# A change to a kernel

A Trainium2 kernel in raw Bass. Each change is traced through the code before it is run; then its result is given, and at the end why.

## The inputs

From the reference program:

~~~python
kernel_name = 'mk_seq_preln_d1_jaxref_r4_0c29ff'
_drawn_inputs = setup_inputs
def setup_inputs(seed: int=0):
    np.random.seed(seed)
    _w = jnp.asarray
    def _L0_attn_setup():
        import jax, jax.numpy as jnp
        import numpy as np
        B, S, D = (2, 512, 512)
        H, HD = (16, 128)
        RD = 64
        ND = HD - RD
        KVR, QR = (128, 256)
        BASE = 10000.0
        NEG = -1e+30
        def _apply_rope(t):
            half = RD // 2
            seq = t.shape[2]
            inv_freq = 1.0 / BASE ** (jnp.arange(half, dtype=jnp.float32) / half)
            ang = jnp.arange(seq, dtype=jnp.float32)[:, None] * inv_freq
            cos, sin = (jnp.cos(ang), jnp.sin(ang))
            t1, t2 = (t[..., :half], t[..., half:])
            return jnp.concatenate([t1 * cos - t2 * sin, t1 * sin + t2 * cos], axis=-1)
        key = jax.random.key(seed)
        ks = jax.random.split(key, 9)
        def w(k, shape):
            return jax.random.normal(k, shape, jnp.float32) * shape[0] ** (-0.5)
        return {'x': jax.random.normal(ks[0], (B, S, D), jnp.float32), 'Wq_down': w(ks[1], (D, QR)), 'Wq_up': w(ks[2], (QR, H * ND)), 'Wq_rope': w(ks[3], (QR, H * RD)), 'Wkv_down': w(ks[4], (D, KVR)), 'Wk_up': w(ks[5], (KVR, H * ND)), 'Wk_rope': w(ks[6], (D, H * RD)), 'Wv_up': w(ks[7], (KVR, H * HD)), 'Wo': w(ks[8], (H * HD, D))}
    _L0_attn_in = _L0_attn_setup()
    def _L0_ffn_setup():
        import jax, jax.numpy as jnp
        import numpy as np
        D_MODEL = 512
        D_EXPERT = 2048
        EPS = 1e-08
        def ternary_quant(w):
            scale = jnp.mean(jnp.abs(w)) + EPS
            q = jnp.clip(jnp.round(w / scale), -1.0, 1.0) * scale
            return w + jax.lax.stop_gradient(q - w)
        key = jax.random.key(seed)
        k_x, k_up, k_gate, k_down = jax.random.split(key, 4)
        std_in = 1.0 / np.sqrt(D_MODEL)
        std_exp = 1.0 / np.sqrt(D_EXPERT)
        return {'x': jax.random.normal(k_x, (4, 512, D_MODEL), dtype=jnp.float32), 'W_up': jax.random.normal(k_up, (D_EXPERT, D_MODEL), dtype=jnp.float32) * std_in, 'W_gate': jax.random.normal(k_gate, (D_EXPERT, D_MODEL), dtype=jnp.float32) * std_in, 'W_down': jax.random.normal(k_down, (D_MODEL, D_EXPERT), dtype=jnp.float32) * std_exp}
    _L0_ffn_in = _L0_ffn_setup()
    _d = {'L0_attn_x': _L0_attn_in['x'], 'L0_attn_Wq_down': _L0_attn_in['Wq_down'], 'L0_attn_Wq_up': _L0_attn_in['Wq_up'], 'L0_attn_Wq_rope': _L0_attn_in['Wq_rope'], 'L0_attn_Wkv_down': _L0_attn_in['Wkv_down'], 'L0_attn_Wk_up': _L0_attn_in['Wk_up'], 'L0_attn_Wk_rope': _L0_attn_in['Wk_rope'], 'L0_attn_Wv_up': _L0_attn_in['Wv_up'], 'L0_attn_Wo': _L0_attn_in['Wo'], 'L0_ffn_W_up': _L0_ffn_in['W_up'], 'L0_ffn_W_gate': _L0_ffn_in['W_gate'], 'L0_ffn_W_down': _L0_ffn_in['W_down']}
    _x0 = _d['L0_attn_x']
    _d['L0_attn_x'] = jax.random.normal(jax.random.fold_in(jax.random.key(seed), 1), (1, 2048, 512), dtype=_x0.dtype)
    del _x0
    return _d
def setup_inputs(seed=0):
    import zlib
    import numpy as np
    out = dict(_drawn_inputs(seed))
    spreads = {}
    factors = {}
    for name, (base, spread) in spreads.items():
        noise = np.random.default_rng([zlib.crc32(name.encode()), seed]).standard_normal(out[name].shape)
        drawn = base * np.exp(spread * noise) if base else spread * noise
        out[name] = jnp.asarray(drawn.astype(out[name].dtype))
    for name, factor in factors.items():
        out[name] = (out[name] * factor).astype(out[name].dtype)
    return out
~~~

## The kernel

This version passes the check below. Parts that the changes do not touch are left out, as marked.

~~~python
from contextlib import ExitStack
import numpy as np
import concourse.bass as bass
from concourse import mybir
ALU = mybir.AluOpType
ACT = mybir.ActivationFunctionType
AX_X = mybir.AxisListType.X
F32 = mybir.dt.float32
F32R = mybir.dt.float32r
BF16 = mybir.dt.bfloat16
P = 128
LN_EPS = 1e-5
QUANT_EPS = 1e-8
NEG = -1e30
ROPE_BASE = 10000.0
T, D = 2048, 512
H, HD, RD = 16, 128, 64
# ... lines 18 to 23 left out
NT = T // P
CH = 512
NC = T // CH
TC = CH // P
PAIRS = H // 2
SCALE = float(HD) ** -0.5
def parts(hi, lo):
    return ((hi, hi), (hi, lo), (lo, hi))
# ... lines 32 to 34 left out
def load_pair_weights(sp, hbm, pair_w, pair, loaded):
    cols = bass.ds(pair * P, P)
    for name, s0, k in (("Wq_rope", ROT_Q, KQ), ("Wk_rope", ROT_K, KD), ("Wq_up", PLAIN_Q, KQ), ("Wk_up", PLAIN_K, 1)):
        sp.dma_start(pair_w["raw"][:, s0:s0 + k, :],
                     hbm[name].rearrange("(k p) n -> p k n", p=P)[:, :, cols]).then_inc(loaded, 16)
def pair_views(pair_w, j):
    raw, (hi, lo) = pair_w["raw"], pair_w["split"][j]
    views = []
    for f in range(2):
        put = [z[:, 0:PLAIN_Q, :].rearrange("p k (f h r) -> p k f h r", h=2, f=2)[:, :, f] for z in (hi, lo)]
        views.append((raw[:, 0:PLAIN_Q, :].rearrange("p k (h f r) -> p k f h r", h=2, f=2)[:, :, f], *put))
    views.append(tuple(z[:, PLAIN_Q:NSL, :] for z in (raw, hi, lo)))
    return views
def latents(nc, hbm, keep, pair_w, xT, qlatT, kvT):
    ident, kv = keep["ident"], keep["kv"]
# ... lines 50 to 53 left out
    with ExitStack() as ctx:
        def sb(name, shape, dt=F32):
            return ctx.enter_context(nc.sbuf_tensor(name, shape, dt))
        def sem(name):
            return ctx.enter_context(nc.semaphore(name))
        x = sb("x", [P, NT, D])
        w_raw = sb("wlat_raw", [P, KD, QR + KVR])
        w = [sb(f"wlat_{n}", [P, KD, QR + KVR], F32R) for n in ("hi", "lo")]
# ... lines 62 to 65 left out
        ps = ctx.enter_context(nc.psum_tensor("ps_lat", [P, 8, CH], F32))
# ... lines 67 to 89 left out
        def lat(dst, m, c):
            cols = slice(c * CH, (c + 1) * CH)
            return qlatT[dst][:, m, cols] if m < KQ else kvT[dst][:, cols]
        def lat_scale(m):
            return SCALE if m < KQ else 1.0
        block = ctx.enter_context(nc.Block())
        @block.sync
        def _(sp):
            for c in range(NC):
                rows = slice(TC * c, TC * (c + 1))
                sp.dma_start(x[:, rows, :], hbm["x"].rearrange("(t p) d -> p t d", p=P)[:, rows, :]
                             ).then_inc(x_loaded[c], 16)
                if c == 0:
                    sp.dma_start(w_raw[:, :, 0:QR],
                                 hbm["Wq_down"].rearrange("(k p) n -> p k n", p=P)).then_inc(wlat_loaded, 16)
                    sp.dma_start(w_raw[:, :, QR:QR + KVR],
                                 hbm["Wkv_down"].rearrange("(k p) n -> p k n", p=P)).then_inc(wlat_loaded, 16)
                    sp.dma_start(ident[:], hbm["ident"]).then_inc(ident_loaded, 16)
            load_pair_weights(sp, hbm, pair_w, 0, pair_loaded)
# ... lines 109 to 156 left out
        def _(pool):
# ... lines 158 to 165 left out
            for raw, hi, lo in pair_views(pair_w, 0):
                nc.gpsimd.tensor_tensor(lo, raw, hi.bitcast(F32), ALU.subtract)
        @block.scalar
        def _(act):
# ... lines 170 to 173 left out
            for c in range(AHEAD):
                root(c)
                if c == 0:
                    act.wait_ge(wlat_loaded, 32)
                    nc.scalar.copy(w[0][:], w_raw[:]).then_inc(wlat_hi_ready, 1)
            for c in range(NC + 2):
                for i in range(TC):
                    if c < NC:
                        t = TC * c + i
                        act.wait_ge(xt_ready, t + 1)
                        nc.scalar.copy(xT[0][:, :, t * P:(t + 1) * P],
# ... lines 185 to 189 left out
                if c >= 2:
                    act.wait_ge(kv_hi_turned, c - 1)
                    nc.scalar.copy(kv[0][:, TC * (c - 2):TC * (c - 1), :],
# ... lines 193 to 195 left out
                if c == SPLIT_AT:
                    act.wait_ge(pair_loaded, 16 * PAIR_LOADS)
                    for n, (raw, hi, _lo) in enumerate(pair_views(pair_w, 0)):
                        last = nc.scalar.copy(hi, raw)
                    last.then_inc(pair_hi_ready, 1)
        @block.tensor
        def _(pe):
            pe.wait_ge(ident_loaded, 16)
            for c in range(NC + 2):
                for i in range(TC):
                    if c < NC:
# ... lines 207 to 210 left out
                        for k in range(KD):
                            last = nc.tensor.transpose(ps[:, t % 2, k * P:(k + 1) * P],
                                                       x[:, t, k * P:(k + 1) * P], ident[:, :])
                        last.then_inc(xt_ready, 1)
                    if 1 <= c <= NC and i < NL:
# ... lines 216 to 222 left out
                        for k in range(KD):
                            for a, b in parts(0, 1):
                                last = nc.tensor.matmul(ps[:, LAT0 + i, :], w[a][:, k, i * P:(i + 1) * P],
# ... lines 226 to 228 left out
                        last.then_inc(lat_ready, 1)
                if c >= 2:
                    pe.wait_ge(lat_lo_ready, NL * (c - 1))
                    for part, done, copied in ((0, kv_hi_turned, kv_hi_copied), (1, kv_lo_turned, kv_lo_copied)):
                        if c > 2:
                            pe.wait_ge(copied, c - 2)
                        for q in range(TC):
                            t = TC * (c - 2) + q
                            last = nc.tensor.transpose(ps[:, KV0 + part, q * P:(q + 1) * P],
                                                       kvT[part][:, t * P:(t + 1) * P].bitcast(F32), ident[:, :])
                        last.then_inc(done, 1)
def heads_inputs(nc, hbm, keep, pair_w, xT, qlatT, kvT):
    ident = keep["ident"]
# ... lines 242 to 245 left out
    with ExitStack() as ctx:
        def sb(name, shape, dt=F32):
            return ctx.enter_context(nc.sbuf_tensor(name, shape, dt))
        def sem(name):
            return ctx.enter_context(nc.semaphore(name))
        cos, sin = sb("cos", [P, T]), sb("sin", [P, T])
        w = pair_w["split"]
        wv_raw = sb("wv_raw", [P, 2, P])
        wvT = [sb(f"wvT_{n}", [P, 2, P], F32R) for n in ("hi", "lo")]
        wo_raw = sb("wo_raw", [P, 2, D])
        wo = [sb(f"wo_{n}", [P, 2, D], F32R) for n in ("hi", "lo")]
        wvo_out = sb("wvo_out", [P, 2, D])
# ... lines 258 to 261 left out
        ps = ctx.enter_context(nc.psum_tensor("ps_proj", [P, 8, CH], F32))
# ... lines 263 to 287 left out
        def load_weights(sp, pair):
            heads = bass.ds(pair * 2, 2)
            load_pair_weights(sp, hbm, pair_w, pair, w_loaded)
            sp.dma_start(wv_raw[:], hbm["Wv_up"].rearrange("p (h n) -> p h n", n=P)[:, heads, :]
                         ).then_inc(w_loaded, 16)
            sp.dma_start(wo_raw[:], hbm["Wo"].rearrange("(h p) n -> p h n", p=P)[:, heads, :]
                         ).then_inc(w_loaded, 16)
        def split_hi(j):
            for raw, hi, _lo in pair_views(pair_w, j):
                last = nc.scalar.copy(hi, raw)
            last.then_inc(w_hi_ready, 1)
        def split_lo(j):
            for raw, hi, lo in pair_views(pair_w, j):
                last = nc.gpsimd.tensor_tensor(lo, raw, hi.bitcast(F32), ALU.subtract)
            last.then_inc(w_lo_ready, 1)
        block = ctx.enter_context(nc.Block())
        @block.sync
        def _(sp):
            sp.dma_start(cos[:], hbm["cos"]).then_inc(tables_loaded, 16)
            sp.dma_start(sin[:], hbm["sin"]).then_inc(tables_loaded, 16)
            with sp.Fori(0, PAIRS // 2) as i:
                for j in range(2):
                    pair = 2 * i + j
                    following = sp.snap((pair + 1) % PAIRS)
                    for c in range(NC):
                        toks = slice(c * CH, (c + 1) * CH)
                        for g in range(2):
                            sp.wait_ge(rot_done, PER_PAIR * j + 2 * c + g + 1)
                            sp.dma_start(hbm["rotT"][ROT[g][0], bass.ds(pair, 1), :, toks],
                                         rot_out[:, g, :]).then_inc(rot_stored[g], 16)
                        for g in range(2):
                            sp.wait_ge(plain_done, PER_PAIR * j + 2 * c + g + 1)
                            sp.dma_start(hbm["plainT"][PLAIN[g][0], bass.ds(pair, 1), :, toks],
# ... lines 321 to 324 left out
                    sp.dma_start(hbm["wvo"].rearrange("(h p) n -> p h n", p=P)[:, bass.ds(2 * following, 2), :],
# ... lines 326 to 330 left out
        def _(act):
            for s in (*plain_stored, wvo_stored):
                act.sem_inc(s, 16)
            with act.Fori(0, PAIRS // 2) as i:
                for j in range(2):
                    for c in range(NC):
                        if c == NC - 1:
                            act.wait_ge(wv_turned, j + 1)
                            nc.scalar.copy(wvT[0][:], ps[:, WV_BANK, 0:2 * P].rearrange("p (h n) -> p h n", h=2)
                                           ).then_inc(wv_hi_ready, 1)
                        for g in range(2):
# ... lines 342 to 344 left out
                            nc.scalar.copy(plain_out[:, g, :], ps[:, PLAIN0 + g, :]).then_inc(plain_taken, 1)
# ... lines 346 to 348 left out
                        if c == 1:
# ... lines 350 to 352 left out
                            nc.scalar.copy(wo[0][:], wo_raw[:]).then_inc(wo_hi_ready, 1)
# ... lines 354 to 356 left out
                    nc.scalar.copy(wvo_out[:], ps[:, WVO0:WVO0 + 2, :]).then_inc(wvo_copied, 1)
# ... lines 358 to 418 left out
        def _(pe):
# ... lines 420 to 422 left out
            with pe.Fori(0, PAIRS // 2) as i:
                for j in range(2):
# ... lines 425 to 434 left out
                    for c in range(NC):
                        toks = slice(c * CH, (c + 1) * CH)
                        if c == NC - 1:
                            pe.wait_ge(wv_landed, j + 1)
                            for h in range(2):
                                last = nc.tensor.transpose(ps[:, WV_BANK, h * P:(h + 1) * P],
                                                           wv_raw[:, h, :], ident[:, :])
                            last.then_inc(wv_turned, 1)
# ... lines 443 to 452 left out
                    for h in range(2):
                        for n, (a, b) in enumerate(parts(0, 1)):
                            last = nc.tensor.matmul(ps[:, WVO0 + h, :], wvT[a][:, h, :], wo[b][:, h, :],
                                                    start=(n == 0), stop=(n == 2))
                    last.then_inc(wvo_ready, 1)
                pe.sem_inc(w_lo_ready, -2)
                pe.sem_inc(wv_landed, -2)
                pe.sem_inc(rot_bank_free, -2 * PER_PAIR)
                pe.sem_inc(plain_bank_free, -2 * PER_PAIR)
                pe.sem_inc(wv_lo_ready, -2)
QCH = 256
TPU = QCH // P
UPH = T // QCH
UNITS = 2 * UPH
PIECE = CH
# ... lines 468 to 476 stand in the diff
    in_turn = {}
    for u in range(UNITS):
        n = u % UPH + 1
        for s in range(n):
            in_turn.setdefault(2 * u + 3 + (s >= (n + 1) // 2), []).append(first[u] + s)
    plan = []
    scored = softened = 0
    def soften(softmax, count):
        nonlocal softened
        for _ in range(min(count, len(softmax))):
            plan.append(softmax.pop(0))
            softened += 1
    for g in range(TPU * UNITS + 5):
        todo = in_turn.get(g, [])
# ... lines 491 to 500 stand in the diff
        for p in range(len(score)):
            leaves = max(scored + p - RING + 1 - softened, 0)
            at.append(min(max(at[-1] + 1 if at else 0, leaves + 1 if leaves else 0), len(todo)))
        def score_next(k):
            nonlocal scored
            while score and at[0] <= k:
                soften(softmax, scored - RING + 1 - softened)
                plan.append(score.pop(0))
                at.pop(0)
                scored += 1
        if todo and todo[0] in first:
            score_next(0)
            plan.append(("turn", todo[0], *steps[todo[0]]))
            at = [max(x - 1, 0) for x in at]
        for k, n in enumerate(todo + [None]):
            if n is not None and n + 1 < len(steps) and n + 1 not in first:
                plan.append(("turn", n + 1, *steps[n + 1]))
            soften(softmax, 1)
# ... lines 519 to 521 left out
            if n is not None:
                plan.append(("values", n, *steps[n]))
            if out:
                plan.append(out.pop(0))
            if n is not None and (n + 1 == len(steps) or n + 1 in first):
                plan.append(("sums", steps[n][0]))
        soften(softmax, len(softmax))
        j, c = divmod(g // TPU, UPH)
        k = TPU * (c - 3) + g % TPU
        if j < 2 and 0 <= k < SPLITS:
            plan.append(("split", j, k))
    return plan
# ... lines 534 to 540 stand in the diff
    with ExitStack() as ctx:
        def sb(name, shape, dt=F32):
            return ctx.enter_context(nc.sbuf_tensor(name, shape, dt))
        def sem(name):
            return ctx.enter_context(nc.semaphore(name))
        k_raw, q_raw, w_raw = sb("k_raw", [P, T]), sb("q_raw", [P, T]), sb("wvo_raw", [P, D])
        k = [[sb(f"k_{n}{j}", [P, T], F32R) for n in ("hi", "lo")] for j in range(2)]
# ... lines 548 to 569 stand in the diff
        first_split = sem("first_split")
        raw_free = sem("raw_free")
        split_hi_ready = sem("split_hi_ready")
        split_ready = sem("split_ready")
        scores_ready = sem("scores_ready")
        max_done = sem("max_done")
        bias_ready = sem("bias_ready")
        exp_done = sem("exp_done")
        turn_ready = sem("turn_ready")
        turned_hi_ready = sem("turned_hi_ready")
        turned_hi_told = sem("turned_hi_told")
        turned_lo_ready = sem("turned_lo_ready")
        o_ready = sem("o_ready")
        o_hi_ready = sem("o_hi_ready")
        o_lo_ready = sem("o_lo_ready")
# ... lines 585 to 590 stand in the diff
            pr, raw = bass.ds(pair, 1), (q_raw, k_raw)[n]
            sp.dma_start(raw[0:ND, toks], hbm["plainT"][n, pr, ND * head:ND * (head + 1), toks]).then_inc(done, 16)
            for f in range(2):
                r = P // 2 * f + HALF * head
                sp.dma_start(raw[ND + HALF * f:ND + HALF * (f + 1), toks],
                             hbm["rotT"][n, pr, r:r + HALF, toks]).then_inc(done, 16)
        def load_wvo(sp, pair, head, done):
            sp.dma_start(w_raw[:], hbm["wvo"].rearrange("(q h p) n -> q h p n", h=2, p=P)[bass.ds(pair, 1), head, :, :]
                         ).then_inc(done, 16)
        def load_head(sp, pair, head):
            load_wvo(sp, pair, head, w_loaded)
            load_qk(sp, pair, head, 1, slice(0, T), k_loaded)
            load_qk(sp, pair, head, 0, slice(0, T), q_loaded)
        def split_views(j, n):
            if n == 0:
                return w_raw[:], w[j][0][:], w[j][1][:]
            raw, (hi, lo) = (k_raw, k[j]) if n % 2 else (q_raw, q[j])
            cols = slice((n - 1) // 2 * CH, ((n - 1) // 2 + 1) * CH)
            return raw[:, cols], hi[:, cols], lo[:, cols]
        def split_hi(act, j, n, heads_before):
            if n < 3:
                loaded, loads = ((w_loaded, 1), (k_loaded, 3), (q_loaded, 3))[n]
                act.wait_ge(loaded, 16 * loads * (heads_before + 1))
            raw, hi, _ = split_views(j, n)
            nc.scalar.copy(hi, raw).then_inc(split_hi_ready, 1)
        def split_lo(pool, j, n, before):
            pool.wait_ge(split_hi_ready, before + n + 1)
            raw, hi, lo = split_views(j, n)
            nc.gpsimd.tensor_tensor(lo, raw, hi.bitcast(F32), ALU.subtract).then_inc(split_ready, 1)
        block = ctx.enter_context(nc.Block())
        @block.sync
        def _(sp):
            for n in (1, 0):
                load_qk(sp, 0, 0, n, slice(0, CH), first_loaded[0])
            sp.dma_start(mask_raw[:], hbm["mask"]).then_inc(mask_loaded, 16)
            for s in (*keep["rot_stored"], *keep["plain_stored"], keep["wvo_stored"]):
                sp.wait_ge(s, 16)
            load_wvo(sp, 0, 0, first_loaded[0])
            for n in (1, 0):
                load_qk(sp, 0, 0, n, slice(CH, T), first_loaded[1])
            for m in range(NC):
                rows = slice(TC * m, TC * (m + 1))
                sp.dma_start(y[:, rows, :], hbm["x"].rearrange("(t p) d -> p t d", p=P)[:, rows, :]
                             ).then_inc(y_loaded[m], 16)
            sp.wait_ge(first_split, 1)
            with sp.Fori(0, PAIRS) as i:
                for j in range(2):
                    sp.wait_ge(raw_free, j + 1)
                    load_head(sp, i if j == 0 else sp.snap((i + 1) % PAIRS), 1 - j)
# ... lines 640 to 645 stand in the diff
            pool.drain().then_inc(raw_free, 1)
            with pool.Fori(0, PAIRS) as i:
                for j in range(2):
                    for n in range(SPLITS):
                        split_lo(pool, 1 - j, n, SPLITS * j)
                    pool.drain().then_inc(raw_free, 1)
                pool.sem_inc(split_hi_ready, -2 * SPLITS)
        @block.scalar
        def _(act):
            act.wait_ge(first_loaded[0], 16 * 7)
            for n in range(FIRST):
                raw, hi, _ = split_views(0, n)
                nc.scalar.copy(hi, raw).then_inc(first_hi_ready, 1)
            act.wait_ge(mask_loaded, 16)
            nc.scalar.copy(mask[:], mask_raw[:])
            nc.scalar.copy(identb[:], ident[:]).then_inc(mask_ready, 1)
            act.wait_ge(first_loaded[1], 16 * 6)
            for n in range(FIRST, SPLITS):
                raw, hi, _ = split_views(0, n)
                nc.scalar.copy(hi, raw).then_inc(split_hi_ready, 1)
            with act.Fori(0, PAIRS) as i:
                for kind, *args in plan:
                    if kind == "split":
                        j, n = args
                        split_hi(act, 1 - j, n, j)
# ... lines 671 to 677 stand in the diff
                                             bias=bias_of(u, t),
                                             accum_out=sums[:, u % 4, t, p:p + 1]).then_inc(exp_done, 1)
# ... lines 680 to 686 stand in the diff
                        nc.scalar.copy(o[0][:, u % 2, :], ps_o[:, u % 2, 0:QCH]).then_inc(o_hi_ready, 1)
                act.sem_inc(k_loaded, -96)
                act.sem_inc(q_loaded, -96)
                act.sem_inc(w_loaded, -32)
                act.sem_inc(bias_ready, -TPU * UNITS)
                act.sem_inc(turn_ready, -NSTEPS)
                act.sem_inc(o_ready, -UNITS)
        @block.vector
        def _(dve):
            for n in range(FIRST):
                dve.wait_ge(first_hi_ready, n + 1)
                raw, hi, lo = split_views(0, n)
                nc.vector.tensor_tensor(lo, raw, hi.bitcast(F32), ALU.subtract).then_inc(first_lo_ready, 1)
            with dve.Fori(0, PAIRS) as i:
                maxima = 0
# ... lines 702 to 708 stand in the diff
                        put = bias_of(u, t) if whole else negmax[:, t, p:p + 1]
                        nc.vector.tensor_reduce(put, ps_scores[:, n % RING, 0:tile[p][1]], AX_X, ALU.max,
                                                negate=True).then_inc(bias_ready if whole else max_done, 1)
                        if p + 1 == len(tile) and not whole:
                            maxima += len(tile)
                            dve.wait_ge(max_done, maxima)
                            nc.vector.tensor_reduce(bias_of(u, t), negmax[:, t, 0:len(tile)], AX_X, ALU.min
                                                    ).then_inc(bias_ready, 1)
                    if kind == "turn":
# ... lines 718 to 725 stand in the diff
                        dve.wait_ge(o_hi_ready, u + 1)
                        nc.vector.tensor_tensor(o[1][:, u % 2, :], ps_o[:, u % 2, 0:QCH],
                                                o[0][:, u % 2, :].bitcast(F32), ALU.subtract).then_inc(o_lo_ready, 1)
                    if kind == "out":
# ... lines 730 to 736 stand in the diff
                            dve.wait_ge(share_done, 2 * u + 2)
                        row = TPU * (u % UPH) + t
                        if u < UPH and row % TC == 0:
                            dve.wait_ge(y_loaded[row // TC], 16)
                        nc.vector.scalar_tensor_tensor(y[:, row, :], ps_o[:, u % 2, :], share[:, u % 2, t:t + 1], y[:, row, :],
                                                       ALU.mult, ALU.add).then_inc(out_added, 1)
                dve.sem_inc(scores_ready, -NPIECES)
                dve.sem_inc(max_done, -maxima)
                dve.sem_inc(turned_hi_ready, -NSTEPS)
                dve.sem_inc(o_hi_ready, -UNITS)
                dve.sem_inc(out_ready, -TPU * UNITS)
                dve.sem_inc(share_done, -2 * UNITS)
# ... lines 749 to 754 stand in the diff
            pe.sem_inc(first_split, 1)
            pe.sem_inc(turned_lo_ready, 2)
            pe.sem_inc(out_added, 1)
            with pe.Fori(0, PAIRS) as i:
                for kind, *args in plan:
                    if kind == "scores":
# ... lines 761 to 790 stand in the diff
                        if s == 0:
                            pe.wait_ge(out_added, 1 + max(TPU * (u - 1), 0))
                        products = [(x, z, kb) for x, z in ((0, 0), (1, 0), (0, 1)) for kb in range(2)]
                        for m, (x, z, kb) in enumerate(products):
                            if m == 0:
                                pe.wait_ge(turned_hi_told, n + 1)
# ... lines 797 to 803 stand in the diff
                            last.then_inc(o_ready, 1)
                    if kind == "out":
                        u, t = args
                        if t == 0 and u % UPH == 0:
                            pe.wait_ge(split_ready, SPLITS * (u // UPH) + 1)
                        if t == 0:
                            pe.wait_ge(o_lo_ready, u + 1)
                        pe.wait_ge(out_added, TPU * u + t + 1)
                        for m, (x, z) in enumerate(parts(0, 1)):
                            last = nc.tensor.matmul(ps_o[:, u % 2, :], o[x][:, u % 2, t * P:(t + 1) * P], w[u // UPH][z][:],
                                                    start=(m == 0), stop=(m == 2))
                        last.then_inc(out_ready, 1)
                pe.sem_inc(split_ready, -2 * SPLITS)
                pe.sem_inc(exp_done, -NPIECES)
                pe.sem_inc(turned_hi_told, -NSTEPS)
                pe.sem_inc(turned_lo_ready, -NSTEPS)
                pe.sem_inc(o_lo_ready, -UNITS)
                pe.sem_inc(out_added, -TPU * UNITS)
ET = E // P
QUARTERS = 4
def ternary_weights(nc, hbm, keep, ffn):
    y, ident = keep["y"], keep["ident"]
    wT, scale, mv, rstd = ffn["wT"], ffn["scale"], ffn["mv"], ffn["rstd"]
    QW = D * E // P // QUARTERS
    sources = (hbm["W_up"].rearrange("(r p) n -> p r n", p=P),
               hbm["W_gate"].rearrange("(r p) n -> p r n", p=P),
               hbm["W_down"].rearrange("(r p) n -> p r n", p=P))
    with ExitStack() as ctx:
        def sb(name, shape, dt=F32):
            return ctx.enter_context(nc.sbuf_tensor(name, shape, dt))
        def sem(name):
            return ctx.enter_context(nc.semaphore(name))
# ... lines 836 to 838 left out
        total = sb("abs_total", [P, 3])
        bound = sb("bound", [P, 3, 2])
        ones = sb("ones", [P, P])
        identb = sb("identb3", [P, P], BF16)
        bn = sb("bn3", [P, 2, 6])
        std = sb("std3", [P, NT])
        ps_turn = ctx.enter_context(nc.psum_tensor("ps_signs", [P, 4, 2 * CH], BF16))
        ps_sum = ctx.enter_context(nc.psum_tensor("ps_abs", [P, CH], F32))
# ... lines 847 to 861 left out
        block = ctx.enter_context(nc.Block())
# ... lines 863 to 875 left out
        def _(act):
            nc.scalar.copy(identb[:], ident[:]).then_inc(identb_ready, 1)
# ... lines 878 to 887 left out
            for m in range(3):
                for q in range(QUARTERS):
                    if m < 2:
                        abs_sum(m + 1, q)
                    for b in range(4):
                        act.wait_ge(signs_turned, 16 * m + 4 * q + b + 1)
                        turned = ps_turn[:, b, 0:CH]
                        if m < 2:
                            put = wT[m][:, b, q * CH:(q + 1) * CH]
                        else:
                            put = wT[m][:, 4 * b:4 * b + 4, q * P:(q + 1) * P]
                            turned = turned.rearrange("p (e n) -> p e n", e=4)
                        nc.scalar.copy(put, turned).then_inc(signs_copied, 1)
# ... lines 901 to 904 left out
        def _(dve):
# ... lines 906 to 913 left out
            for m in range(3):
                dve.wait_ge(abs_summed, m + 1)
                nc.vector.tensor_reduce(total[:, m:m + 1], ps_sum[:, 4 * m:4 * m + 4], AX_X, ALU.add
                                        ).then_inc(scale_done, 1)
                dve.wait_ge(scale_done, 3 * m + 1)
                nc.vector.tensor_scalar(scale[:, m:m + 1], total[:, m:m + 1], 1.0 / (D * E), QUANT_EPS,
# ... lines 920 to 936 left out
        def _(pe):
            pe.wait_ge(ones_ready, 1)
            pe.wait_ge(identb_ready, 1)
            for m in range(3):
# ... lines 941 to 943 left out
                for q in range(QUARTERS):
                    n = QUARTERS * m + q
                    pe.wait_ge(signs_ready, n + 1)
                    for b in range(4):
                        if n:
                            pe.wait_ge(signs_copied, 4 * (n - 1) + b + 1)
                        for r in range(4):
                            at = (r * D + b * P) if m < 2 else (4 * b + r) * P
                            last = nc.tensor.transpose(ps_turn[:, b, r * P:(r + 1) * P],
                                                       signs[:, n % 2, at:at + P], identb[:])
                        last.then_inc(signs_turned, 1)
def feed_forward(nc, hbm, keep, ffn, out):
    y, ident = keep["y"], keep["ident"]
# ... lines 957 to 959 left out
    with ExitStack() as ctx:
        def sb(name, shape, dt=F32):
            return ctx.enter_context(nc.sbuf_tensor(name, shape, dt))
        def sem(name):
            return ctx.enter_context(nc.semaphore(name))
        xn = sb("xn3", [P, 2, D])
        hT = [sb(f"hT_{n}", [P, 2, KD, CH], F32R) for n in ("hi", "lo")]
        gated = sb("gated", [P, CH])
        hidden = sb("hidden", [P, CH])
        hid = [sb(f"hidden_{n}", [P, 2, CH], F32R) for n in ("hi", "lo")]
        result = sb("result", [P, TC, D])
        ps_acc = ctx.enter_context(nc.psum_tensor("ps_acc", [P, TC, D], F32))
        ps_up = ctx.enter_context(nc.psum_tensor("ps_up", [P, 2, CH], F32))
        ps_gate = ctx.enter_context(nc.psum_tensor("ps_gate", [P, CH], F32))
        ps_turn = ctx.enter_context(nc.psum_tensor("ps_turn3", [P, D], F32))
# ... lines 975 to 988 left out
        block = ctx.enter_context(nc.Block())
        def h_tile(part, slot, t):
            return hT[part][:, bass.ds(slot, 1), :, t * P:(t + 1) * P]
        def turned():
            return ps_turn[:].rearrange("p (k n) -> p k n", k=KD)
        @block.vector
        def _(dve):
            def normalise(chunk, t):
                row = bass.ds(chunk * TC + t, 1)
                nc.vector.tensor_scalar(xn[:, t % 2, :], y[:, row, :], mv[:, row, 0], rstd[:, row],
                                        ALU.subtract, ALU.mult).then_inc(xn_ready, 1)
            def h_low(slot, t, count):
                dve.wait_ge(h_hi_ready, count)
                nc.vector.tensor_tensor(h_tile(1, slot, t), turned(), h_tile(0, slot, t).bitcast(F32),
# ... lines 1003 to 1047 left out
        def _(act):
            def h_high(slot, t, count):
                act.wait_ge(turn_ready, count)
                nc.scalar.copy(h_tile(0, slot, t), turned()).then_inc(h_hi_ready, 1)
# ... lines 1052 to 1054 left out
            with act.Fori(0, NC) as i:
                slot = act.snap((i + 1) % 2)
                for e in range(ET):
# ... lines 1058 to 1061 left out
                    nc.scalar.copy(hid[0][:, e % 2, :], hidden[:]).then_inc(hid_hi_ready, 1)
# ... lines 1063 to 1068 left out
        def _(pe):
            def turn(t):
                pe.wait_ge(xn_ready, t + 1)
                for k in range(KD):
                    last = nc.tensor.transpose(ps_turn[:, k * P:(k + 1) * P],
                                               xn[:, t % 2, k * P:(k + 1) * P], ident[:])
                last.then_inc(turn_ready, 1)
            def down(e):
                pe.wait_ge(hid_lo_ready, e + 1)
                for t in range(TC):
                    if e == 0:
                        pe.wait_ge(acc_free, t + 1)
                    for part in range(2):
                        last = nc.tensor.matmul(ps_acc[:, t, :], hid[part][:, e % 2, t * P:(t + 1) * P],
                                                wT[DOWN][:, e, :], start=(e == 0 and part == 0),
                                                stop=(e == ET - 1 and part == 1))
                    if e == ET - 1:
                        last.then_inc(acc_ready, 1)
# ... lines 1087 to 1090 left out
            with pe.Fori(0, NC) as i:
                slot = pe.snap(i % 2)
                pe.wait_ge(h_lo_ready, TC)
                for e in range(ET):
                    for m, bank, ready in ((UP, ps_up[:, e % 2, :], up_ready), (GATE, ps_gate[:], gate_ready)):
# ... lines 1096 to 1098 left out
                        for kk in range(KD):
                            for part in range(2):
                                last = nc.tensor.matmul(bank, wT[m][:, kk, e * P:(e + 1) * P],
                                                        hT[part][:, bass.ds(slot, 1), kk, :],
                                                        start=(kk == 0 and part == 0),
                                                        stop=(kk == KD - 1 and part == 1))
                        last.then_inc(ready, 1)
# ... lines 1106 to 1114 left out
def program(nc, hbm, out):
    hbm["plainT"] = nc.dram_tensor("plainT", [2, PAIRS, P, T], F32, kind="Internal").ap()
    hbm["rotT"] = nc.dram_tensor("rotT", [2, PAIRS, P, T], F32, kind="Internal").ap()
    hbm["wvo"] = nc.dram_tensor("wvo", [H * P, D], F32, kind="Internal").ap()
    def sb(owner, name, shape, dt=F32):
        return owner.enter_context(nc.sbuf_tensor(name, shape, dt))
    def two(owner, name, shape):
        return [sb(owner, f"{name}_{n}", shape, F32R) for n in ("hi", "lo")]
    with ExitStack() as ctx:
        keep = {"ident": sb(ctx, "ident", [P, P])}
        place = nc.sbuf_base
        keep["y"] = sb(ctx, "y", [P, NT, D])
        qlatT = [nc.alloc_sbuf_tensor_at(f"qlatT_{n}", [P, KQ, T], F32R, offset=place + i * KQ * T * 4)
                 for i, n in enumerate(("hi", "lo"))]
        with ExitStack() as c1:
            keep["kv"] = two(c1, "kv", [P, NT, KVR])
            for n in ("rot", "plain"):
                keep[f"{n}_stored"] = [c1.enter_context(nc.semaphore(f"{n}_stored{g}")) for g in range(2)]
            keep["wvo_stored"] = c1.enter_context(nc.semaphore("wvo_stored"))
            with ExitStack() as c2:
                xT, kvT = two(c2, "xT", [P, KD, T]), two(c2, "kvT", [P, T])
                pair_w = {"raw": sb(c2, "pair_raw", [P, NSL, P]),
                          "split": [two(c2, f"pair{j}", [P, NSL, P]) for j in range(2)]}
                latents(nc, hbm, keep, pair_w, xT, qlatT, kvT)
                heads_inputs(nc, hbm, keep, pair_w, xT, qlatT, kvT)
            attention(nc, hbm, keep)
        ffn = {"wT": [sb(ctx, f"wT_{n}", shape, F32R) for n, shape in
                      (("up", [P, KD, E]), ("gate", [P, KD, E]), ("down", [P, ET, D]))],
               "scale": sb(ctx, "scale", [P, 3]), "mv": sb(ctx, "mv3", [P, NT, 2]), "rstd": sb(ctx, "rstd3", [P, NT])}
        ternary_weights(nc, hbm, keep, ffn)
        feed_forward(nc, hbm, keep, ffn, out)
def constants():
    freq = (np.float32(1.0) / np.power(np.float32(ROPE_BASE), np.arange(HALF, dtype=np.float32) / np.float32(HALF)))
    angle = (np.arange(T, dtype=np.float32)[:, None] * freq.astype(np.float32)).T
# ... lines 1149 to 1156 stand in the diff
    import concourse.bacc as bacc
    from concourse.bass_utils import run_bass_kernel_spmd
    nc = bacc.Bacc("TRN2", target_bir_lowering=False, num_devices=1)
    arrays = {}
    for name in NAMES:
        a = np.ascontiguousarray(inputs[f"L0_{'ffn' if name in ('W_up', 'W_gate', 'W_down') else 'attn'}_{name}"])
        arrays[name] = a.reshape(T, D) if name == "x" else a
    arrays.update(constants())
    hbm = {n: nc.dram_tensor(f"in_{n}", a.shape, mybir.dt.from_np(a.dtype), kind="ExternalInput").ap()
           for n, a in arrays.items()}
    out = nc.dram_tensor("out", [T, D], F32, kind="ExternalOutput").ap()
    program(nc, hbm, out)
    r = run_bass_kernel_spmd(nc, [{f"in_{n}": a for n, a in arrays.items()}], core_ids=[0])
    return r.results[0]["out"].reshape(1, T, D)
~~~

## The check

Each version is built for the chip and then run in the instruction-level simulator with its race detector on. The run must end, and the outputs must be finite and agree with the reference within bounds. A version can fail by a data race, a semaphore race, a deadlock, NaN or inf, wrong values, a read of memory that it has not written, or a refusal by the build. The simulator fills memory that was never written with NaN and refuses most reads of bytes that still belong to an earlier tile.

## Change 1, to the kernel above

~~~diff
--- before.py
+++ after.py
@@ -468,9 +468,11 @@
 RING = 4
 SPLITS = 2 * NC + 1
 FIRST = 3
-def pieces(c):
-    keys = (c + 1) * QCH
+def pieces(c, t):
+    keys = c * QCH + (t + 1) * P
     return [(k, min(PIECE, keys - k)) for k in range(0, keys, PIECE)]
+def npieces(c):
+    return len(pieces(c, 0))
 def attention_plan():
     steps = [(u, s) for u in range(UNITS) for s in range(u % UPH + 1)]
     first = [steps.index((u, 0)) for u in range(UNITS)]
@@ -491,10 +493,10 @@
         score, softmax, out = [], [], []
         if g < TPU * UNITS:
             u, t = divmod(g, TPU)
-            score = [("scores", u, t, p) for p in range(len(pieces(u % UPH)))]
+            score = [("scores", u, t, p) for p in range(npieces(u % UPH))]
         if 0 < g <= TPU * UNITS:
             u, t = divmod(g - 1, TPU)
-            softmax = [("exp", u, t, p) for p in range(len(pieces(u % UPH)))]
+            softmax = [("exp", u, t, p) for p in range(npieces(u % UPH))]
         if g >= 5:
             out = [("out", *divmod(g - 5, TPU))]
         at = []
@@ -534,7 +536,7 @@
 def attention(nc, hbm, keep):
     y, kv, ident = keep["y"], keep["kv"], keep["ident"]
     plan = attention_plan()
-    tile_pieces = [(u, t, p) for u in range(UNITS) for t in range(TPU) for p in range(len(pieces(u % UPH)))]
+    tile_pieces = [(u, t, p) for u in range(UNITS) for t in range(TPU) for p in range(npieces(u % UPH))]
     NPIECES = len(tile_pieces)
     NSTEPS = sum(e[0] == "values" for e in plan)
     piece_no = {x: n for n, x in enumerate(tile_pieces)}
@@ -548,22 +550,23 @@
         q = [[sb(f"q_{n}{j}", [P, T], F32R) for n in ("hi", "lo")] for j in range(2)]
         w = [[sb(f"wvo_{n}{j}", [P, D], F32R) for n in ("hi", "lo")] for j in range(2)]
         probs = sb("probs", [P, 2, TPU, T])
-        turned = [sb(f"turned_{n}", [P, 2, 2, QCH], F32R) for n in ("hi", "lo")]
+        turned = [sb(f"turned_{n}", [P, 4, 2 * QCH], F32R) for n in ("hi", "lo")]
         o = [sb(f"o_{n}", [P, 2, QCH], F32R) for n in ("hi", "lo")]
         negmax = sb("negmax", [P, 2, RING])
         bias = sb("bias", [P, 2, TPU])
         sums = sb("sums", [P, 4, TPU, RING])
         total = sb("total", [P, 2, TPU])
         share = sb("share", [P, 2, TPU])
-        mask_raw = sb("mask_raw", [P, TPU, QCH])
-        mask = sb("mask", [P, TPU, QCH], BF16)
+        mask_raw = sb("mask_raw", [P, P])
+        mask = sb("mask", [P, P], BF16)
         identb = sb("identb", [P, P], BF16)
         ps_scores = ctx.enter_context(nc.psum_tensor("ps_scores", [P, RING, PIECE], F32))
-        ps_turn = ctx.enter_context(nc.psum_tensor("ps_turn", [P, 2, 2, QCH], F32))
+        ps_turn = ctx.enter_context(nc.psum_tensor("ps_turn", [P, 2, 2 * QCH], F32))
         ps_o = ctx.enter_context(nc.psum_tensor("ps_o", [P, 2, D], F32))
         y_loaded = [sem(f"y_loaded{m}") for m in range(NC)]
         mask_loaded = sem("mask_loaded")
         mask_ready = sem("mask_ready")
+        zeros_ready = sem("zeros_ready")
         k_loaded, q_loaded, w_loaded = sem("k_loaded"), sem("q_loaded"), sem("wvo_loaded")
         first_loaded = [sem(f"first_loaded{i}") for i in range(2)]
         first_hi_ready, first_lo_ready = sem("first_hi_ready"), sem("first_lo_ready")
@@ -585,6 +588,12 @@
         out_ready = sem("out_ready")
         share_done = sem("share_done")
         out_added = sem("out_added")
+        def last_step(u, s):
+            return s == u % UPH
+        def turned_part(part, n, u, s):
+            return turned[part][:, n % 2 + 2 * last_step(u, s), P * last_step(u, s):]
+        def turned_psum(n, u, s):
+            return ps_turn[:, n % 2, P * last_step(u, s):]
         def bias_of(u, t):
             return bias[:, u % 2, t:t + 1]
         def load_qk(sp, pair, head, n, toks, done):
@@ -640,6 +649,8 @@
                 sp.sem_inc(raw_free, -2)
         @block.gpsimd
         def _(pool):
+            for part in range(2):
+                nc.gpsimd.memset(turned[part][:, 2:4, 0:P].bitcast(F32), 0.0).then_inc(zeros_ready, 1)
             for n in range(FIRST, SPLITS):
                 split_lo(pool, 0, n, -FIRST)
             pool.sem_inc(split_hi_ready, FIRST - SPLITS)
@@ -671,7 +682,7 @@
                     if kind == "exp":
                         u, t, p = args
                         n = piece_no[u, t, p]
-                        first_key, keys = pieces(u % UPH)[p]
+                        first_key, keys = pieces(u % UPH, t)[p]
                         act.wait_ge(bias_ready, TPU * u + t + 1)
                         nc.scalar.activation(probs[:, u % 2, t, first_key:first_key + keys],
                                              ps_scores[:, n % RING, 0:keys], ACT.Exp,
@@ -680,7 +691,7 @@
                     if kind == "turn":
                         n, u, s = args
                         act.wait_ge(turn_ready, n + 1)
-                        nc.scalar.copy(turned[0][:, n % 2], ps_turn[:, n % 2]).then_inc(turned_hi_ready, 1)
+                        nc.scalar.copy(turned_part(0, n, u, s), turned_psum(n, u, s)).then_inc(turned_hi_ready, 1)
                     if kind == "sums":
                         u, = args
                         act.wait_ge(o_ready, u + 1)
@@ -702,7 +713,7 @@
                 for kind, *args in plan:
                     if kind == "scores":
                         u, t, p = args
-                        tile = pieces(u % UPH)
+                        tile = pieces(u % UPH, t)
                         n = piece_no[u, t, p]
                         dve.wait_ge(scores_ready, n + 1)
                         whole = len(tile) == 1
@@ -718,8 +729,8 @@
                         n, u, s = args
                         dve.wait_ge(turned_hi_ready, n + 1)
                         dve.sem_inc(turned_hi_told, 1)
-                        nc.vector.tensor_tensor(turned[1][:, n % 2], ps_turn[:, n % 2],
-                                                turned[0][:, n % 2].bitcast(F32),
+                        nc.vector.tensor_tensor(turned_part(1, n, u, s), turned_psum(n, u, s),
+                                                turned_part(0, n, u, s).bitcast(F32),
                                                 ALU.subtract).then_inc(turned_lo_ready, 1)
                     if kind == "sums":
                         u, = args
@@ -730,7 +741,7 @@
                         u, t = args
                         dve.wait_ge(out_ready, TPU * u + t + 1)
                         if t == 0:
-                            nc.vector.tensor_reduce(total[:, u % 2, :], sums[:, u % 4, :, 0:len(pieces(u % UPH))],
+                            nc.vector.tensor_reduce(total[:, u % 2, :], sums[:, u % 4, :, 0:npieces(u % UPH)],
                                                     AX_X, ALU.add).then_inc(share_done, 1)
                             dve.wait_ge(share_done, 2 * u + 1)
                             nc.vector.reciprocal(share[:, u % 2, :], total[:, u % 2, :]).then_inc(share_done, 1)
@@ -749,6 +760,7 @@
         @block.tensor
         def _(pe):
             pe.wait_ge(mask_ready, 1)
+            pe.wait_ge(zeros_ready, 2)
             pe.sem_inc(exp_done, RING)
             pe.wait_ge(first_lo_ready, FIRST)
             pe.sem_inc(split_ready, FIRST)
@@ -761,30 +773,32 @@
                         u, t, p = args
                         j, c = divmod(u, UPH)
                         n = piece_no[u, t, p]
-                        first_key, keys = pieces(c)[p]
+                        first_key, keys = pieces(c, t)[p]
                         row = TPU * c + t
                         if c % 2 == 0 and (t, p) == (0, 0):
                             pe.wait_ge(split_ready, SPLITS * j + FIRST + c)
                         pe.wait_ge(exp_done, n + 1)
-                        diagonal = first_key + keys == (c + 1) * QCH
+                        diagonal = first_key + keys == (row + 1) * P
+                        cols = max(keys, QCH)
                         for m, (x, z) in enumerate(parts(0, 1)):
-                            last = nc.tensor.matmul(ps_scores[:, n % RING, 0:keys], q[j][x][:, row * P:(row + 1) * P],
-                                                    k[j][z][:, first_key:first_key + keys],
+                            last = nc.tensor.matmul(ps_scores[:, n % RING, 0:cols], q[j][x][:, row * P:(row + 1) * P],
+                                                    k[j][z][:, first_key:first_key + cols],
                                                     start=(m == 0), stop=(m == 2 and not diagonal))
                         if diagonal:
-                            last = nc.tensor.matmul(ps_scores[:, n % RING, keys - QCH:keys], identb[:], mask[:, t, :],
+                            last = nc.tensor.matmul(ps_scores[:, n % RING, keys - P:keys], identb[:], mask[:],
                                                     start=False, stop=True)
                         last.then_inc(scores_ready, 1)
                     if kind == "turn":
                         n, u, s = args
                         if s == 0:
-                            pe.wait_ge(exp_done, RING + piece_no[u, TPU - 1, len(pieces(u % UPH)) - 1] + 1)
+                            pe.wait_ge(exp_done, RING + piece_no[u, TPU - 1, npieces(u % UPH) - 1] + 1)
                         pe.wait_ge(turned_lo_ready, n + 1)
-                        for kb in range(2):
-                            for t in range(TPU):
-                                key = (2 * s + kb) * P
-                                last = nc.tensor.transpose(ps_turn[:, n % 2, kb, t * P:(t + 1) * P],
-                                                           probs[:, u % 2, t, key:key + P], ident[:])
+                        for at, (kb, t) in enumerate(((1, 0), (1, 1), (0, 0), (0, 1))):
+                            if last_step(u, s) and at == 0:
+                                continue
+                            key = (2 * s + kb) * P
+                            last = nc.tensor.transpose(ps_turn[:, n % 2, at * P:(at + 1) * P],
+                                                       probs[:, u % 2, t, key:key + P], ident[:])
                         last.then_inc(turn_ready, 1)
                     if kind == "values":
                         n, u, s = args
@@ -797,7 +811,8 @@
                             if z and kb == 0:
                                 pe.wait_ge(turned_lo_ready, 2 + n + 1)
                             last = nc.tensor.matmul(ps_o[:, u % 2, 0:QCH], kv[x][:, 2 * s + kb, :],
-                                                    turned[z][:, n % 2, kb, :],
+                                                    turned[z][:, n % 2 + 2 * last_step(u, s),
+                                                              (1 - kb) * QCH:(2 - kb) * QCH],
                                                     start=(s == 0 and m == 0),
                                                     stop=(s == u % UPH and m == len(products) - 1))
                         if s == u % UPH:
@@ -1149,8 +1164,8 @@
     cos = np.tile(np.cos(angle).astype(np.float32), (4, 1))
     sin = np.tile(np.sin(angle).astype(np.float32), (4, 1))
     sin[P // 2:] *= np.float32(-1.0)
-    query = np.arange(QCH).reshape(TPU, P).T[:, :, None]
-    mask = np.where(np.arange(QCH)[None, None, :] > query, np.float32(NEG), np.float32(0.0)).astype(np.float32)
+    query, key = np.arange(P)[:, None], np.arange(P)[None, :]
+    mask = np.where(key > query, np.float32(NEG), np.float32(0.0)).astype(np.float32)
     return {"ident": np.eye(P, dtype=np.float32), "mask": mask, "cos": cos, "sin": sin}
 NAMES = ("x", "Wq_down", "Wq_up", "Wq_rope", "Wkv_down", "Wk_up", "Wk_rope", "Wv_up", "Wo", "W_up", "W_gate", "W_down")
 def kernel(**inputs):
~~~

### Trace

1. Hunks in diff order.
 - `pieces(c, t)` makes key counts depend on the 128-row tile. `npieces(c)` is `len(pieces(c, 0))`, used in the plan, `tile_pieces`, the total reduce and PE's turn wait.
 - `turned` goes from `[P, 2, 2, 256]` to `[P, 4, 512]`, twice. `mask_raw` and `mask` shrink to `[P, P]`. `ps_turn` is reshaped to `[P, 2, 512]`. Semaphore `zeros_ready` is new.
 - `last_step`, `turned_part` and `turned_psum` are new helpers.
 - Pool gets two memsets at the head of its attention program, on `turned[part][:, 2:4, 0:P]`.
 - ACT exp and turn, and DVE max and turn, use the new extents.
 - PE waits `zeros_ready` ≥ 2; the scores, mask, transposes and values are re-indexed.
 - The host mask becomes one 128x128 triangle.

2. Piece counts. c=0 gives 128 and 256 keys, one piece each. c=1 gives 384 and 512, one each. c=2 gives 640 and 768, two each. c=7 gives 1920 and 2048, four each. `npieces` therefore holds for both t, and the counts of `piece_no`, `NPIECES` and the ring are unchanged.

3. Scores. For c=2, t=0 the second piece is (512, 128), so `cols` = 256. It reads `k` at 512:768, inside the range that the same `split_ready` wait covered before. For c=7, t=0 the last piece is (1536, 384) with cols 384. Row 14 gives (14+1)*128 = 1920 = 1536+384, so `diagonal` holds. The mask matmul writes columns keys-128:keys, which the earlier products covered. Columns 128:256 of the padded case are unmasked, but DVE and ACT stop at `keys`. The values are right.

4. Mask. The host array is (128, 128), `mask_raw` is [P, P], and key > query within the diagonal block is the correct triangle for both t. The shapes agree.

5. Does any transpose read unwritten `probs`? For t=0 the exps stop at 256c+128. The only block beyond that is s=c, kb=1, t=0, which is `at == 0` and is skipped by `continue`. Steps s<c need keys below 256c, which both tiles write.

6. Turn layout. Position 0 is (kb 1, t 0), 1 is (1,1), 2 is (0,0), 3 is (0,1). Values reads `(1 - kb) * QCH` onward: kb=1 gets 0:256 and kb=0 gets 256:512. That matches. On a last step ACT and DVE handle 128:512 of slot 2 or 3 (384 columns on both sides), and 0:128 comes from the memset. Nothing in the loop writes those 128 columns again.

7. Reuse of a turned slot. Turn n+1 is queued on PE after values n-1, and ACT's copy of n+1 waits `turn_ready` ≥ n+2. MATMULs complete in program order, so values n-1 has finished reading its slot. The parity is kept, and last-step slots use the same parity.

8. Space in attention: ident 512, y 32768, kv 16384, raws 18432, k and q 65536, w 8192, probs 32768, turned 16384, o 4096, small tensors about 256, masks and identb 1024. The total is about 196352 bytes, under the roughly 208 KiB usable on trn2 that the Trainium skill's SBUF page gives. PSUM stays at 4+2+2 banks.

9. The new memsets. Operand: Pool, SBUF, fp32 view, legal for the engine. Whether the builder accepts an F32R matmul operand partly written through a float32 view is something the Trainium skill does not say. `zeros_ready` reaches 2 once and PE waits for 2 before its loop, so the later reads are ordered.

10. What lay in those bytes before? The memsets are the first Pool instructions of this block and wait for nothing. Offsets counted from the end of `kv`, the common base of both phases:
 - Attention: k_raw and q_raw 0–16384, w_raw to 18432, k and q to 83968, w to 92160, probs to 124928, turned hi to 133120, turned lo to 141312.
 - Zeros in hi: 129024–129536 and 131072–131584. Zeros in lo: 137216–137728 and 139264–139776.
 - Heads phase: xT to 65536, kvT to 81920, pair raw and splits (NSL = 2+4+2+1 = 9, five of 4608) to 104960, cos and sin to 121344, wv_raw to 122368, wvT to 124416, wo_raw to 128512, wo hi to 132608, wo lo to 136704, `wvo_out` 136704–140800.
 The hi zeros fall in old `wo` hi, which only compute engines touch. The lo zeros fall inside `wvo_out`.

11. Who still uses `wvo_out`? SP ends each pair with `sp.dma_start(hbm["wvo"]...` from it, counted in `wvo_stored`. ACT raises that semaphore by 16 at the start, and attention's SP does `sp.wait_ge(s, 16)` on `keep["wvo_stored"]`, so the final store is expected to be in flight when the new block begins. The Trainium skill's DMA page says only the completion semaphore orders a DMA with what follows, and most of the roughly 2 µs cost is completion latency.

12. Was every old writer gated? ACT waits `first_loaded[0]` ≥ 112, whose seventh load, `load_wvo`, is issued after SP's stored waits. DVE and Pool follow ACT's hi semaphores. Only SP's own DMAs run ahead of the waits. Old `mask_raw` began near 137424 and also overlaid `wvo_out`, but its load and the store are both SP DMAs, and the DMA page says a later descriptor's completion on one engine's queue implies the earlier one finished reading. So its passing does not show that a block's end waits for DMAs. The Pool memset has no such relation. A block-end barrier of engines does not cover a DMA that SP already issued. The block-end code is not printed.

13. Would `zeros_ready` or a later wait help? No. It orders PE after the memset, not the memset after the store. No printed wait stands between the last `wvo` store and the lo memset.

14. Weighing. Masks, pieces, layout, space and semaphore counts all close. The open fault is Pool's unguarded memset of `turned` lo, slots 2 and 3, over `wvo_out` while the last wvo store may still be reading it. The forecast is a data race at the start of attention. Two uncertainties remain: a block end that drains DMAs, which would turn this into a pass, and a builder check on the F32R bytes.

Verdict before the run: it fails with a data race (chance of passing: 32 in 100).

### Result

The version read memory that it had not written, or went out of bounds.

~~~text
RuntimeError: Attempt to read data for sbuf tensor wvo_out (id: 37) accessed memory that's potentially conflicting with
  - turned_lo (line 545, 
~~~

## Trying a fix

Steps 10, 11 and 14 hold: the message's `turned_lo`, its cut line 545 an allocation site, is Pool's unguarded memset, and the refused read of `wvo_out` (id 37) is the last `wvo` store. Pool needs `wvo_stored`; the `mask_raw` load, also ahead of the stored waits, moves behind them.

~~~diff
--- before.py
+++ after.py
@@ -632,7 +632,7 @@
             for n in (1, 0):
                 load_qk(sp, 0, 0, n, slice(0, CH), first_loaded[0])
-            sp.dma_start(mask_raw[:], hbm["mask"]).then_inc(mask_loaded, 16)
             for s in (*keep["rot_stored"], *keep["plain_stored"], keep["wvo_stored"]):
                 sp.wait_ge(s, 16)
+            sp.dma_start(mask_raw[:], hbm["mask"]).then_inc(mask_loaded, 16)
             load_wvo(sp, 0, 0, first_loaded[0])
             for n in (1, 0):
@@ -650,4 +650,5 @@
         @block.gpsimd
         def _(pool):
+            pool.wait_ge(keep["wvo_stored"], 16)
             for part in range(2):
                 nc.gpsimd.memset(turned[part][:, 2:4, 0:P].bitcast(F32), 0.0).then_inc(zeros_ready, 1)
~~~

Pool now waits for the same 16 that SP already waits for, so both memsets follow the store's last read. The store needs nothing from Pool's new block, and no printed attention line lowers `wvo_stored`. ACT already waits for loads issued behind the stored waits, so moving the mask load adds no cycle. No space or count changes. What remains is a fault the early stop hid, such as a misindexed slot or padded column; the recounts in the trace make that unlikely. Chance of passing: 88 in 100.

The patched version passed the check.

The pass bears out the cause; nothing ran on a chip. The patch cures the fault. It gives up the early `mask_raw` load and makes the `part` 0 memset wait too, though those bytes lie outside `wvo_out`. No run tested the moved load alone, so its need is unproven; its new place, near 145616, is past `wvo_out`. The lines that allocate `rot_out` and `plain_out`, also sources of stores, are left out, so whether the early load would fall on one of them cannot be read here. Apart from ACT's first raise, the heads lines that raise and lower `wvo_stored` are left out too; that 16 stands for the end of the last store is taken from SP's own wait and from the pass. "Steps 10, 11 and 14 hold" needs a limit: step 14's "data race" was not the class reported.

## Why change 1 failed

The rule that decides the case is that an issued DMA may still be reading until it completes, and its full completion count shows that it has; it is from the Trainium skill's DMA page. A Pool write into the source of another engine's DMA therefore needs a wait on its own path that shows that DMA complete.

Before the change the same store had no memset beside it. The early compute writers followed `first_loaded[0]` at 112, whose seventh load SP issues after the store waits. On a chip the unguarded memset could store zeros into `hbm["wvo"]`, which attention loads later (not run).

The trace in hindsight. Steps 10, 11 and 13 reached the cause with the right bytes. Step 14 named the wrong class: it forecast a data race, and the run reported memory not written or out of bounds.

The chance of 32 was also high for a finding with no printed wait against it. It leaned on a possible DMA drain at the block end, yet attention's `sp.wait_ge(s, 16)` on the carried-over store semaphores already suggested that stores outlive the block.

Step 12 treated the old early `mask_raw` load, near 137424–139472 and inside `wvo_out`, as ordered because both DMAs are SP's. That order, a later write after an earlier read, holds within one queue of one DMA engine and not across engines. Whether the packets of both DMAs that touch the same bytes share a ring is not shown. The patched version issues the load after the waits.

To carry over. To carry over: when a change adds a write with no wait at the head of a phase that reuses SBUF, compute its byte range against the previous phase's DMA sources and find, on that writer's own path, a wait that shows the store complete: one on the store's full completion count, or one on something issued after such a wait. If old and new names share the bytes, this checker may report a memory conflict and not a data race.
